# A change to a kernel

A Trainium2 kernel in raw Bass. Each change is traced through the code before it is run; then its result is given, and at the end why.

## The inputs

From the reference program:

~~~python
kernel_name = 'mk_xattn_ffn_d1_seqx_r8_5ba744'
~~~

The reference program's inputs, by name, type and shape:

~~~text
x: float32 [16, 256, 128]
ctx_768: float32 [16, 1601, 96]
L0_xattn_Wq: float32 [128, 1024]
L0_xattn_Wk: float32 [96, 1024]
L0_xattn_Wv: float32 [96, 1024]
L0_xattn_Wo: float32 [1024, 128]
L0_xattn_bo: float32 [128]
L0_ffn_router_weight: float32 [32, 128]
L0_ffn_router_bias: float32 [32]
L0_ffn_gate_w: float32 [32, 64, 128]
L0_ffn_up_w: float32 [32, 64, 128]
L0_ffn_down_w: float32 [32, 128, 64]
L0_ffn_shared_gate_w: float32 [128, 128]
L0_ffn_shared_up_w: float32 [128, 128]
L0_ffn_shared_down_w: float32 [128, 128]
~~~

## The kernel

This version passes the check below. Parts that the changes do not touch are left out, as marked.

~~~python
from contextlib import ExitStack
import concourse.bass as bass
from concourse import mybir
ALU = mybir.AluOpType
ACT = mybir.ActivationFunctionType
AX = mybir.AxisListType
F32 = mybir.dt.float32
F32R = mybir.dt.float32r
I32 = mybir.dt.int32
P = 128
BANK = 512
TOP_K, N_EGROUP, TOPK_EGROUP, ROUTE_SCALE = 4, 4, 2, 2.5
EPS = 1e-5
BIG = 1e30
def xattn_moe(nc, x, ctx, Wq, Wk, Wv, Wo, bo, router_w, router_b, gate_w, up_w, down_w,
              sh_gate_w, sh_up_w, sh_down_w, out):
    B, NQ, D = x.shape
    _, NC, DC = ctx.shape
    INNER = Wq.shape[1]
    DH = 64
    H = INNER // DH
    E, EI, _ = gate_w.shape
    SCALE = float(DH) ** -0.5
    assert D == P and NQ == 2 * P and H == 16 and EI * 2 == P and sh_gate_w.shape[0] == P
    GH = 4
    GQ = GH * NQ
    NGB = H // GH
    NG = B * NGB
    FULL = NC // P
    TAIL = NC - FULL * P
    S = FULL + 1
    QT = 4
    SPAD = NGB * QT
    MAXW = 402
    DOUBLES = 4 * MAXW - NC
    NM = 4 * (GQ // P)
    T = B * NQ // P
    NCH = T // 4
    NP = E // 2 + 1
    YW = D + 1
    OW = DC + 1
    stack = ExitStack()
    with stack:
        def sb(where, name, shape, dt=F32):
            return where.enter_context(nc.sbuf_tensor(name, shape, dt))
        def sem(name):
            return stack.enter_context(nc.semaphore(name))
# ... lines 48 to 57 left out
        recip = sb(stack, "recip", [P, 2])
        att = ExitStack()
        xnT = sb(att, "xnT", [P, (B + 1) * NQ])
# ... lines 61 to 65 left out
        cT_hi = sb(att, "cT_hi", [OW, 2, SPAD * P], F32R)
        cT_lo = sb(att, "cT_lo", [DC, 2, SPAD * P], F32R)
        v_hi = sb(att, "v_hi", [P, 2, SPAD, OW], F32R)
        v_lo = sb(att, "v_lo", [P, 2, SPAD, OW], F32R)
        qT_hi = sb(att, "qT_hi", [OW, 2, GQ], F32R)
        qT_lo = sb(att, "qT_lo", [DC, 2, GQ], F32R)
        qT_max = sb(att, "qT_max", [DC, GQ], F32R)
# ... lines 73 to 75 left out
        oT = sb(att, "oT", [OW, GQ])
        with ExitStack() as early:
# ... lines 78 to 81 left out
            WT = sb(early, "WT", [P, 3, P])
        p_full = sb(att, "p_full", [P, 2, GQ])
        p_hi = sb(att, "p_hi", [P, 4, GQ], F32R)
        p_lo = sb(att, "p_lo", [P, 4, GQ], F32R)
# ... lines 86 to 117 left out
        st = stack.enter_context(nc.psum_tensor("st", [P, 2, 2, BANK], F32))
        op = stack.enter_context(nc.psum_tensor("op", [P, 2, BANK], F32))
        side = stack.enter_context(nc.psum_tensor("side", [P, 2, BANK], F32))
# ... lines 121 to 124 left out
        s_set = sem("buffers_preset")
# ... lines 126 to 135 left out
        s_abk = sem("weight_products_kept")
        s_As = sem("A_staged")
        s_cs = sem("context_staged")
        s_fill = sem("side_job_made")
        s_drain = sem("side_job_used")
        s_ch = sem("context_hi_kept")
        s_v = sem("values_split")
        s_qh = sem("queries_hi_kept")
        s_mc = sem("maxima_combined")
        s_ml = sem("maxima_row_landed")
        s_qk = sem("scores_made")
        s_ex = sem("probabilities_made")
        s_lo = sem("probabilities_lo_kept")
        s_pv = sem("output_accumulated")
        s_oe = sem("output_kept")
# ... lines 151 to 172 left out
        x_tok = x.rearrange("b (q p) d -> p (b q) d", p=P)
        out_tok = out.rearrange("b (q p) d -> p (b q) d", p=P)
        both = lambda t: t.rearrange("p a b -> p (a b)")
        J_Q, J_C, J_M = 0, 2, 3
        J_Y = [J_M + NM, J_M + NM + 1, J_M + NM + 3, J_M + NM + 4]
        J_T = J_M + NM + 2
        JOBS = J_T + 3
        J0_Q, J0_M, J0_T = NGB, NGB + 2, NGB + 2 + NM
        JOBS0 = J0_T + 1
        assert JOBS % 2 == 0
        def bank0(j):
            return side[:, j % 2, :]
        def bank(j):
            return side[:, (JOBS0 + j) % 2, :]
        a_ps, b_ps = (side[:, 1, :], op[:, 1, :]), (op[:, 0, :], st[:, 0, 1, :])
        def rows(s):
            return P if s < FULL else TAIL
        def groups(eng, body, before=None):
            with eng.Fori(0, B // 2) as bb:
                for par in range(2):
                    if before:
                        before(eng.snap(bb * 2 + par), bb, par)
                    with eng.Fori(0, NGB) as i:
                        body(eng.snap(bb * (2 * NGB) + (par * NGB) + i), bb * 2 + par, i, par)
        wturns = []
        hi_kept, lo_kept = 0, 1
        for lo in range(0, 3 * NP, 4):
            hi = min(lo + 4, 3 * NP)
# ... lines 201 to 204 left out
        def after_attention(eng):
            eng.wait_ge(s_drain, JOBS0 + JOBS * NG + GH)
            eng.wait_ge(s_v, NG + NGB)
            eng.wait_ge(s_As, NG + 1)
            eng.wait_ge(s_ml, 16 * NG + 16)
            for par in range(2):
                eng.wait_ge(s_nat[par], 48 * (B // 2 + 1))
        block = stack.enter_context(nc.Block())
        @block.sync
        def _(sp):
            sp.dma_start(x1[:, 2:T + 2, :], x_tok).then_inc(s_x, 16)
            def load_context(batch, par):
                src = ctx[batch, 0:FULL * P, :].rearrange("(p t) d -> p t d", t=FULL)
                sp.dma_start(nat[:, par, 0:FULL, :], src).then_inc(s_nat[par], 16)
                sp.dma_start(nat[0:TAIL, par, FULL, :], ctx[batch, FULL * P:NC, :]).then_inc(s_nat[par], 16)
                sp.dma_start(nat[TAIL:TAIL + DOUBLES, par, FULL, :],
                             ctx[batch, 0:DOUBLES, :]).then_inc(s_nat[par], 16)
            sp.wait_ge(s_set, 1)
            load_context(0, 0)
            sp.dma_start(Wq_sb[:, :], Wq).then_inc(s_w, 16)
            sp.dma_start(Wk_sb[:, :], Wk).then_inc(s_w, 16)
            sp.dma_start(Wv_sb[:, :], Wv).then_inc(s_w, 16)
            sp.dma_start(Wo_sb[:, :, :], Wo.rearrange("(c p) n -> p c n", p=P)).then_inc(s_w, 16)
            sp.dma_start(bo_rows[:, :], bo.rearrange("(a d) -> a d", a=1).to_broadcast([P, D])).then_inc(s_w, 16)
            load_context(1, 1)
            def send_max_row(used, slot):
                sp.wait_ge(s_drain, used)
                sp.dma_start(qT_hi[DC:OW, slot, :].bitcast(F32).rearrange("o (a b) -> o a b", b=P),
                             m_row[:, :].bitcast(F32)).then_inc(s_ml, 16)
            send_max_row(JOBS0, 0)
            def before(b, bb, par):
                sp.wait_ge(s_v, b * NGB + NGB)
                sp.wait_ge(s_cs, b * NGB + NGB)
                load_context((bb * 2 + (par + 2)) % B, par)
            def body(G, b, i, par):
                send_max_row(G * JOBS + (JOBS0 + J_T + 1), (i + 1) % 2)
            groups(sp, body, before)
            after_attention(sp)
            for k, (w, shared) in enumerate(((gate_w, sh_gate_w), (up_w, sh_up_w))):
                for two in range(2):
                    src = w.rearrange("(c t) i h -> t i c h", t=2)[two]
                    sp.dma_start(w_nat[two * EI:(two + 1) * EI, k, 0:NP - 1, :], src).then_inc(s_mw, 16)
                sp.dma_start(w_nat[:, k, NP - 1, :], shared).then_inc(s_mw, 16)
            sp.dma_start(w_nat[:, 2, 0:NP - 1, :].rearrange("p c (t i) -> p (c t) i", t=2),
                         down_w.rearrange("e h i -> h e i")).then_inc(s_mw, 16)
            sp.dma_start(w_nat[:, 2, NP - 1, :], sh_down_w).then_inc(s_mw, 16)
            sp.dma_start(rw_nat[:, :], router_w).then_inc(s_mw, 16)
            sp.dma_start(rb_rows[:, :], router_b.rearrange("(a e) -> a e", a=1).to_broadcast([P, E])).then_inc(s_mw, 16)
            with sp.Fori(0, NCH) as c:
                sp.wait_ge(s_fin, c + 2)
                sp.dma_start(out_tok[:, bass.ds(c * 4, 4), :], x1[:, bass.ds(c * 4 + 2, 4), :]).then_inc(s_out, 16)
            sp.wait_ge(s_out, 16 * NCH)
        @block.gpsimd
        def _(pool):
            steps = [0]
            def link(ins):
                steps[0] += 1
                ins.then_inc(s_plink, 1)
                pool.wait_ge(s_plink, steps[0])
            link(pool.memset(ident[:, :], 0.0))
            pool.affine_select(out=ident[:, :], in_=ident[:, :], compare_op=ALU.not_equal, fill=1.0,
                               base=0, pattern=[[-1, P]], channel_multiplier=1).then_inc(s_id, 1)
            pool.wait_ge(s_id, 1)
            def stage_A(g):
                pool.tensor_copy(A_stage[:, :, :], A_all[:, bass.ds(g * GH, GH), :]).then_inc(s_As, 1)
            def stage_context(i, par):
                pool.tensor_copy(c_stage[:, :, :], nat[:, par, bass.ds(i * QT, QT), :]).then_inc(s_cs, 1)
            def split_values(count, i, par):
                tiles = bass.ds(i * QT, QT)
                pool.tensor_copy(v_hi[:, par, tiles, 0:DC], nat[:, par, tiles, :]).then_inc(s_vh, 1)
                pool.wait_ge(s_vh, count + 1)
                pool.tensor_tensor(v_lo[:, par, tiles, 0:DC], nat[:, par, tiles, :],
                                   v_hi[:, par, tiles, 0:DC].bitcast(F32), ALU.subtract).then_inc(s_v, 1)
            pool.wait_ge(s_nat[0], 48)
            for i in range(NGB):
                if i:
                    pool.wait_ge(s_fill, i)
                stage_context(i, 0)
                split_values(i, i, 0)
            pool.wait_ge(s_abk, H // 2)
            stage_A(0)
            pool.wait_ge(s_fill, J0_Q + 2)
            def body(G, b, i, par):
                pool.wait_ge(s_fill, G * JOBS + (JOBS0 - JOBS + J_C + 1))
                stage_A((i + 1) % NGB)
                pool.wait_ge(s_nat[1 - par], (b // 2) * 48 + 48 * (par + 1))
                stage_context(i, 1 - par)
                pool.wait_ge(s_oe, G + 1)
                split_values(G + NGB, i, 1 - par)
            groups(pool, body)
            after_attention(pool)
            link(pool.memset(sel_plain[:, :, :], 0.0))
            pick = sel_plain[:, :, :].rearrange("p c (t i) -> p c t i", t=2)
            for base in (0, -E):
                link(pool.affine_select(out=pick, in_=pick, compare_op=ALU.not_equal, fill=1.0, base=base,
                                        pattern=[[-2, E // 2], [-1, 2], [0, EI]], channel_multiplier=1))
            pool.tensor_copy(sel[:, :, :], sel_plain[:, :, :]).then_inc(s_mp, 1)
            link(pool.iota(turn_i[:, :], pattern=[[-1, E]], base=E, channel_multiplier=0))
            pool.tensor_copy(turn[:, :], turn_i[:, :]).then_inc(s_mp, 1)
            pool.memset(w_cat[:, :, 2 * E:P], 0.0).then_inc(s_mp, 1)
        @block.tensor
        def _(pe):
            pe.sem_inc(s_xt, 1)
            pe.sem_inc(s_lg, 1)
            pe.wait_ge(s_id, 1)
            def turn_tokens(count):
                for u in range(2):
                    k = count + u
                    pe.wait_ge(s_xn, k + 1)
                    if u == 0:
                        pe.wait_ge(s_xT, count + 1)
                    for t in range(4):
                        mm = pe.transpose(st[:, u, 0, t * P:(t + 1) * P], xn[:, u, t, :], ident[:, :])
                    mm.then_inc(s_xt, 1)
            with pe.Fori(0, NCH // 2) as k:
                turn_tokens(k * 2)
            pe.wait_ge(s_w, 80)
            for c in range(H // 2):
# ... lines 323 to 330 left out
                for j in range(2):
                    r = slice(j * DH, (j + 1) * DH)
                    pe.matmul(a_ps[j][:, 0:DC], WT[r, 0, :], WT[r, 1, 0:DC], start=True, stop=True)
                    mm = pe.matmul(b_ps[j][0:DC, 0:P], WT[r, 2, 0:DC], Wo_sb[r, c, :], start=True, stop=True)
                mm.then_inc(s_ab, 1)
            pe.wait_ge(s_abk, H // 2)
            def turn_context(where, count):
                pe.wait_ge(s_cs, count)
                for t in range(QT):
                    mm = pe.transpose(where[0:DC, t * P:(t + 1) * P], c_stage[:, t, :], ident[:, :])
                mm.then_inc(s_fill, 1)
            def project_queries(where, k, batch):
                for h in range(2):
                    mm = pe.matmul(where[0:DC, h * NQ:(h + 1) * NQ], A_stage[:, 2 * k + h, :],
                                   xnT[:, bass.ds(batch * NQ, NQ)], start=True, stop=True)
                mm.then_inc(s_fill, 1)
            def max_scores(where, k, par):
                pe.matmul(where[:, 0:MAXW], qT_max[:, (k // 4) * P:(k // 4 + 1) * P],
                          cT_hi[0:DC, par, (k % 4) * MAXW:(k % 4 + 1) * MAXW],
                          start=True, stop=True).then_inc(s_fill, 1)
            def turn_maxima(where, g):
                pe.wait_ge(s_mc, g + 1)
                pe.transpose(where[0:NM // 4, 0:P], m_neg[:, :], ident[:, :]).then_inc(s_fill, 1)
            def bank_free0(j):
                pe.wait_ge(s_drain, j - 1)
            for i in range(NGB):
                if i >= 2:
                    bank_free0(i)
                turn_context(bank0(i), i + 1)
            pe.wait_ge(s_set, 11)
            pe.wait_ge(s_xT, NCH + 1)
            pe.wait_ge(s_As, 1)
            for k in range(2):
                bank_free0(J0_Q + k)
                project_queries(bank0(J0_Q + k), k, 0)
            pe.wait_ge(s_qh, 4)
            for k in range(NM):
                bank_free0(J0_M + k)
                max_scores(bank0(J0_M + k), k, 0)
            bank_free0(J0_T)
            turn_maxima(bank0(J0_T), 0)
            def scores(G, s, i, par):
                m = rows(s)
                keys = slice(s * P, s * P + m)
                for j in range(2):
                    cols = slice(j * BANK, (j + 1) * BANK)
                    o = st[0:m, s % 2, j, :]
                    pe.matmul(o, cT_hi[:, par, keys], qT_hi[:, i % 2, cols], start=True, stop=False)
                    pe.matmul(o, cT_hi[0:DC, par, keys], qT_lo[:, i % 2, cols], start=False, stop=False)
                    mm = pe.matmul(o, cT_lo[:, par, keys], qT_hi[0:DC, i % 2, cols], start=False, stop=True)
                mm.then_inc(s_qk, 1)
            def weigh(s, par):
                m = rows(s)
                for j in range(2):
                    cols = slice(j * BANK, (j + 1) * BANK)
                    o = op[0:OW, j, :]
                    pe.matmul(o, v_hi[0:m, par, s, :], p_hi[0:m, s % 4, cols], start=(s == 0), stop=False)
                    pe.matmul(o, v_hi[0:m, par, s, :], p_lo[0:m, s % 4, cols], start=False, stop=False)
                    mm = pe.matmul(o, v_lo[0:m, par, s, :], p_hi[0:m, s % 4, cols], start=False,
                                   stop=(s == S - 1))
                mm.then_inc(s_pv, 1)
            def project_head(where, h, g):
                for q in range(2):
                    at = h * NQ + q * P
                    mm = pe.matmul(where[:, q * YW:(q + 1) * YW], oT[:, at:at + P],
                                   B_all[:, g * GH + h, :], start=True, stop=True)
                mm.then_inc(s_fill, 1)
            def body(G, b, i, par):
                n = pe.snap(G * S)
                jobs = pe.snap(G * JOBS + JOBS0)
                def bank_free(j):
                    pe.wait_ge(s_drain, jobs + (j - 1))
                def qk(s):
                    if s == 0:
                        pe.wait_ge(s_ml, G * 16 + 16)
                    elif s >= 2:
                        pe.wait_ge(s_ex, n + (s - 1))
                    scores(G, s, i, par)
                def pv(s):
                    if s == 0:
                        pe.wait_ge(s_v, b * NGB + NGB)
                        pe.wait_ge(s_oe, G + 1)
                    pe.wait_ge(s_lo, n + (s + 1))
                    weigh(s, par)
                def queries(k):
                    bank_free(J_Q + k)
                    if k == 0:
                        pe.wait_ge(s_As, G + 2)
                    project_queries(bank(J_Q + k), k, b + (i + 1) // NGB)
                next_par = (par + (i + 1) // NGB) % 2
                made = [0]
                def maxima(count):
                    if made[0] == 0:
                        pe.wait_ge(s_qh, G * 4 + 8)
                    for _ in range(count):
                        k = made[0]
                        bank_free(J_M + k)
                        max_scores(bank(J_M + k), k, next_par)
                        made[0] += 1
                def head(h):
                    bank_free(J_Y[h])
                    project_head(bank(J_Y[h]), h, (i + (NGB - 1)) % NGB)
                qk(0)
                qk(1)
                queries(0)
                qk(2)
                queries(1)
                pv(0)
                qk(3)
                bank_free(J_C)
                turn_context(bank(J_C), G + (NGB + 1))
                pv(1)
                maxima(2)
                for s in range(4, 11):
                    qk(s)
                    maxima(2)
                    pv(s - 2)
                    maxima(2)
                qk(11)
                maxima(2)
                pv(9)
                head(0)
                qk(12)
                head(1)
                pv(10)
                bank_free(J_T)
                turn_maxima(bank(J_T), G + 1)
                pv(11)
                head(2)
                head(3)
                pv(12)
            groups(pe, body)
            pe.wait_ge(s_oe, NG + 1)
            for h in range(GH):
                pe.wait_ge(s_drain, JOBS0 + JOBS * NG + h - 1)
                project_head(bank(h), h, NGB - 1)
            after_attention(pe)
# ... lines 468 to 495 left out
            with pe.Fori(0, NCH) as c:
                n = pe.snap(c * NP)
                chunk = bass.ds(c * BANK, BANK)
                def three(o, k, p):
                    pe.matmul(o, gu_hi[:, k, p, :], x2T_hi[:, chunk], start=True, stop=False)
                    pe.matmul(o, gu_hi[:, k, p, :], x2T_lo[:, chunk], start=False, stop=False)
                    return pe.matmul(o, gu_lo[:, k, p, :], x2T_hi[:, chunk], start=False, stop=True)
                def down(p):
                    pe.wait_ge(s_hd, n + (p + 1))
                    if p == 0:
                        pe.wait_ge(s_fin, c + 1)
                    for t in range(4):
                        mm = pe.matmul(op[:, 0, t * P:(t + 1) * P], hid[:, p % 3, t * P:(t + 1) * P],
                                       dT[:, p, :], start=(p == 0 and t == 0), stop=(p == NP - 1),
                                       skip_group_check=True)
                    mm.then_inc(s_dn, 1)
                for p in range(NP):
# ... lines 513 to 518 left out
                    if p < NP - 1:
                        mm = pe.matmul(rep_ps[:, p % 2, :], sel[:, p, :], wT[:, chunk], start=True, stop=True)
                    mm.then_inc(s_up, 1)
                    if p >= 1:
                        down(p - 1)
                down(NP - 1)
        @block.scalar
        def _(act):
            act.sem_inc(s_xT, 1)
            act.sem_inc(s_oe, 1)
            act.sem_inc(s_ls, 1)
            act.wait_ge(s_var, 1)
            act.activation(std[:, :], var[:, :], ACT.Sqrt).then_inc(s_std, 1)
            with act.Fori(0, NCH // 2) as k:
                for u in range(2):
                    act.wait_ge(s_xt, k * 2 + (u + 2))
                    act.activation(xnT[:, bass.ds(k * (2 * BANK) + u * BANK, BANK)], st[:, u, 0, :],
                                   ACT.Copy).then_inc(s_xT, 1)
            def context_hi(where, i, par):
                act.activation(cT_hi[0:DC, par, bass.ds(i * BANK, BANK)], where[0:DC, :],
                               ACT.Copy).then_inc(s_ch, 1)
            def queries_hi(where, k, slot):
                cols = slice(k * BANK, (k + 1) * BANK)
                act.activation(qT_max[:, cols], where[0:DC, :], ACT.Copy).then_inc(s_qh, 1)
                act.activation(qT_hi[0:DC, slot, cols], where[0:DC, :], ACT.Copy).then_inc(s_qh, 1)
            act.wait_ge(s_set, 11)
            for i in range(NGB):
                act.wait_ge(s_fill, i + 1)
                context_hi(bank0(i), i, 0)
            for k in range(2):
                act.wait_ge(s_fill, J0_Q + k + 1)
                queries_hi(bank0(J0_Q + k), k, 0)
            act.preload_act_table(ACT.Exp)
            def body(G, b, i, par):
                n = act.snap(G * S)
                jobs = act.snap(G * JOBS + JOBS0)
                def exp(s):
                    m = rows(s)
                    act.wait_ge(s_qk, n + (s + 1))
                    if s >= 2:
                        act.wait_ge(s_lo, n + (s - 1))
                    act.activation(p_full[0:m, s % 2, :], both(st[0:m, s % 2]), ACT.Exp, scale=SCALE)
                    if s >= 4:
                        act.wait_ge(s_pv, n + (s - 3))
                    act.activation(p_hi[0:m, s % 4, :], both(st[0:m, s % 2]), ACT.Exp,
                                   scale=SCALE).then_inc(s_ex, 1)
                def queries(k):
                    act.wait_ge(s_fill, jobs + (J_Q + k + 1))
                    queries_hi(bank(J_Q + k), k, (i + 1) % 2)
                exp(0)
                exp(1)
                queries(0)
                exp(2)
                queries(1)
                exp(3)
                act.wait_ge(s_fill, jobs + (J_C + 1))
                context_hi(bank(J_C), i, 1 - par)
                for s in range(4, S):
                    exp(s)
                act.wait_ge(s_pv, n + S)
                act.activation(oT[:, :], both(op[0:OW]), ACT.Copy).then_inc(s_oe, 1)
            groups(act, body)
            after_attention(act)
            act.wait_ge(s_var, 2)
            act.activation(std[:, :], var[:, :], ACT.Sqrt).then_inc(s_std, 1)
            for j, (lo, cut, hi, _, _) in enumerate(wturns):
# ... lines 585 to 587 left out
                if cut > lo:
                    act.activation(gu[:, lo:cut, :], src[:, 0:cut - lo, :], ACT.Copy).then_inc(s_kh, 1)
                if hi > cut:
                    act.activation(dT[:, cut - 2 * NP:hi - 2 * NP, :], src[:, cut - lo:hi - lo, :],
                                   ACT.Copy).then_inc(s_kh, 1)
            with act.Fori(0, NCH // 2) as k:
                for u in range(2):
# ... lines 595 to 599 left out
                for u in range(2):
                    act.wait_ge(s_lg, k * 2 + (u + 2))
                    act.activation(score[:, bass.ds(k * 8 + u * 4, 4), :],
                                   side[:, 0, 0:4 * E].rearrange("p (a b) -> p a b", b=E),
                                   ACT.Exp, scale=-1.0).then_inc(s_ls, 1)
            for c in range(NCH):
                act.wait_ge(s_wf, c + 1)
                act.activation(wT[:, c * BANK:(c + 1) * BANK], side[:, 1, :], ACT.Copy).then_inc(s_wk, 1)
            with act.Fori(0, NCH) as c:
                n = act.snap(c * NP)
                for p in range(NP):
                    act.wait_ge(s_ga, n + (p + 1))
                    if p >= 2:
                        act.wait_ge(s_hd, n + (p - 1))
                    act.activation(act_g[:, p % 2, :], st[:, 0, p % 2, :], ACT.Silu).then_inc(s_si, 1)
        @block.vector
        def _(dve):
            dve.sem_inc(s_fin, 1)
            steps = [0]
            def link(ins):
                steps[0] += 1
                ins.then_inc(s_link, 1)
                dve.wait_ge(s_link, steps[0])
            def layernorm_stats(base, count):
                with dve.Fori(0, T) as t:
                    dve.bn_stats(stats[:, t, :], x1[:, t + 2, :]).then_inc(s_st, 1)
                dve.wait_ge(s_st, T * count)
                me, m2e, mo, m2o = (stats[:, :, j] for j in (1, 2, 4, 5))
                link(dve.tensor_tensor(mean[:, :], me, mo, ALU.add))
# ... lines 629 to 633 left out
                dve.scalar_tensor_tensor(var[:, :], dif[:, :], 0.25, var[:, :], ALU.mult,
                                         ALU.add).then_inc(s_var, 1)
                dve.wait_ge(s_std, count)
                link(dve.reciprocal(rstd[:, :], std[:, :]))
            def normalise(k, u, base):
                dve.wait_ge(s_xt, k * 2 + (base + 1))
                for t in range(4):
                    tile = k * 8 + (u * 4 + t)
                    ins = dve.tensor_scalar(xn[:, u, t, :], x1[:, tile + 2, :], mean[:, bass.ds(tile, 1)],
                                            rstd[:, bass.ds(tile, 1)], ALU.subtract, ALU.mult)
                ins.then_inc(s_xn, 1)
            for k, (ap, value) in enumerate((
                    (nat[:, :, :, :], 0.0), (B_all[DC:OW, :, :], 0.0), (cT_hi[DC:OW, :, :].bitcast(F32), 1.0),
                    (v_hi[:, :, :, DC:OW].bitcast(F32), 1.0), (v_lo[:, :, :, DC:OW].bitcast(F32), 0.0),
                    (xnT[:, B * NQ:(B + 1) * NQ], 0.0), (oT[0:DC, :], 0.0), (oT[DC:OW, :], 1.0),
                    (x1[:, 0:2, :], 0.0), (B_all[0:DC, :, D:YW], 0.0))):
                dve.memset(ap, value).then_inc(s_set, 1)
            dve.wait_ge(s_set, 2)
            dve.memset(B_all[DC:OW, :, D:YW], 1.0).then_inc(s_set, 1)
            dve.wait_ge(s_x, 16)
            layernorm_stats(0, 1)
# ... lines 655 to 661 left out
            for c in range(H // 2):
                dve.wait_ge(s_wt, c + 1)
                dve.tensor_copy(WT[:, 0, :], side[:, 0, 0:P])
                dve.tensor_copy(WT[:, 1, 0:DC], side[:, 0, P:P + DC])
                dve.tensor_copy(WT[:, 2, 0:DC], side[:, 0, 2 * P:2 * P + DC]).then_inc(s_wT, 1)
                if c == 0:
                    dve.wait_ge(s_set, 11)
                dve.wait_ge(s_ab, c + 1)
                for j in range(2):
                    dve.tensor_copy(A_all[:, 2 * c + j, :], a_ps[j][:, 0:DC])
                    ins = dve.tensor_copy(B_all[0:DC, 2 * c + j, 0:D], b_ps[j][0:DC, 0:P])
                ins.then_inc(s_abk, 1)
            def context_lo(where, count, i, par):
                dve.wait_ge(s_ch, count)
                cols = bass.ds(i * BANK, BANK)
                dve.tensor_tensor(cT_lo[:, par, cols], where[0:DC, :],
                                  cT_hi[0:DC, par, cols].bitcast(F32), ALU.subtract).then_inc(s_drain, 1)
            def queries_lo(where, count, k, slot):
                dve.wait_ge(s_qh, count)
                cols = slice(k * BANK, (k + 1) * BANK)
                dve.tensor_tensor(qT_lo[:, slot, cols], where[0:DC, :],
                                  qT_max[:, cols].bitcast(F32), ALU.subtract).then_inc(s_drain, 1)
            def reduce_max(where, filled, k):
                dve.wait_ge(s_fill, filled)
                dve.tensor_reduce(m_part[:, k:k + 1], where[:, 0:MAXW], AX.X, ALU.max).then_inc(s_drain, 1)
            def combine_max(reduced):
                dve.wait_ge(s_drain, reduced)
                dve.tensor_reduce(m_neg[:, :], m_part[:, :].rearrange("p (a b) -> p a b", b=4), AX.X,
                                  ALU.max, negate=True).then_inc(s_mc, 1)
            def keep_max_rows(where, filled):
                dve.wait_ge(s_fill, filled)
                dve.tensor_copy(m_row[:, :], where[0:NM // 4, 0:P]).then_inc(s_drain, 1)
            def add_head(where, filled, count, batch1):
                dve.wait_ge(s_fill, filled)
                ys = where[:, 0:2 * YW].rearrange("p (q y) -> p q y", q=2)
                dve.reciprocal(recip[:, :].rearrange("p (q y) -> p q y", q=2), ys[:, :, D:YW]).then_inc(s_rc, 1)
                dve.wait_ge(s_rc, count)
                for q in range(2):
                    tile = batch1 * 2 + q
                    ins = dve.scalar_tensor_tensor(x1[:, tile, :], ys[:, q, 0:D], recip[:, q:q + 1],
                                                   x1[:, tile, :], ALU.mult, ALU.add)
                ins.then_inc(s_drain, 1)
            for i in range(NGB):
                context_lo(bank0(i), i + 1, i, 0)
# ... lines 706 to 708 left out
                reduce_max(bank0(J0_M + k), J0_M + k + 1, k)
            combine_max(J0_M + NM)
            keep_max_rows(bank0(J0_T), J0_T + 1)
            def body(G, b, i, par):
                n = dve.snap(G * S)
                jobs = dve.snap(G * JOBS + JOBS0)
                batch1 = b + (i + (NGB - 1)) // NGB
                def lo(s):
                    m = rows(s)
                    dve.wait_ge(s_ex, n + (s + 1))
                    dve.tensor_tensor(p_lo[0:m, s % 4, :], p_full[0:m, s % 2, :],
                                      p_hi[0:m, s % 4, :].bitcast(F32), ALU.subtract).then_inc(s_lo, 1)
                made = [0]
                def maxima(count):
                    for _ in range(count):
                        k = made[0]
                        reduce_max(bank(J_M + k), jobs + (J_M + k + 1), k)
                        made[0] += 1
                def head(h):
                    dve.wait_ge(s_drain, jobs + J_Y[h])
                    add_head(bank(J_Y[h]), jobs + (J_Y[h] + 1), G * GH + (h + 1), batch1)
                lo(0)
                lo(1)
                queries_lo(bank(J_Q), G * 4 + 6, 0, (i + 1) % 2)
                lo(2)
                queries_lo(bank(J_Q + 1), G * 4 + 8, 1, (i + 1) % 2)
                context_lo(bank(J_C), G + (NGB + 1), i, 1 - par)
                maxima(2)
                for s in range(4, 11):
                    lo(s - 1)
                    maxima(4)
                lo(10)
                maxima(2)
                combine_max(jobs + (J_M + NM))
                head(0)
                head(1)
                lo(11)
                dve.wait_ge(s_ml, G * 16 + 16)
                keep_max_rows(bank(J_T), jobs + (J_T + 1))
                lo(12)
                head(2)
                head(3)
            groups(dve, body)
            for h in range(GH):
                dve.wait_ge(s_drain, JOBS0 + JOBS * NG + h)
                add_head(bank(h), JOBS0 + JOBS * NG + h + 1, NG * GH + h + 1, B)
            after_attention(dve)
# ... lines 756 to 781 left out
            EG = E // N_EGROUP
# ... lines 783 to 848 left out
_INS = ['x', 'ctx_768', 'L0_xattn_Wq', 'L0_xattn_Wk', 'L0_xattn_Wv', 'L0_xattn_Wo', 'L0_xattn_bo',
        'L0_ffn_router_weight', 'L0_ffn_router_bias', 'L0_ffn_gate_w', 'L0_ffn_up_w', 'L0_ffn_down_w',
        'L0_ffn_shared_gate_w', 'L0_ffn_shared_up_w', 'L0_ffn_shared_down_w']
def kernel(**inputs):
# ... lines 853 to 857 left out
    for name in _INS:
        a = np.ascontiguousarray(inputs[name])
        arrays[f"in_{name}"] = a
        args.append(nc.dram_tensor(f"in_{name}", a.shape, mybir.dt.from_np(a.dtype), kind="ExternalInput").ap())
    out = nc.dram_tensor("out_x", inputs["x"].shape, F32, kind="ExternalOutput").ap()
# ... lines 863 to 866 left out
~~~

## The check

Each version is built for the chip and then run in the instruction-level simulator with its race detector on. The run must end, and the outputs must be finite and agree with the reference within bounds. A version can fail by a data race, a semaphore race, a deadlock, NaN or inf, wrong values, a read of memory that it has not written, or a refusal by the build. The simulator fills memory that was never written with NaN and refuses most reads of bytes that still belong to an earlier tile. The race detector takes semaphore waits and drains, with what follows from them, as order. Queue order serves between TensorE's matmuls and transposes, except in the row-tile case below; on another engine it does not order a compute instruction's write after an earlier compute instruction's read, whatever the distance. It also counts as data races, when nothing orders them, two engines on one PSUM bank and 32-partition quadrant, reads included; two matmuls from different row tiles of one tiling mode into one bank and quadrant; and two Pool instructions in which different Q7 cores both read or both write the same 16 partitions, the cores being counted from each operand's start partition. A wait on an engine's compute instruction covers its earlier compute instructions. Most reads of SBUF or PSUM bytes last written under another tensor's name are refused, padding included.

## Change 1, to the kernel above

~~~diff
--- before.py
+++ after.py
@@ -173,12 +173,16 @@
         x_tok = x.rearrange("b (q p) d -> p (b q) d", p=P)
         out_tok = out.rearrange("b (q p) d -> p (b q) d", p=P)
         both = lambda t: t.rearrange("p a b -> p (a b)")
-        J_Q, J_C, J_M = 0, 2, 3
-        J_Y = [J_M + NM, J_M + NM + 1, J_M + NM + 3, J_M + NM + 4]
-        J_T = J_M + NM + 2
-        JOBS = J_T + 3
-        J0_Q, J0_M, J0_T = NGB, NGB + 2, NGB + 2 + NM
-        JOBS0 = J0_T + 1
+        SLOTS = {2: ("MM", "MM"), 3: ("MM", "MM"), 4: ("MC", "MM"), 5: ("MM", "MM"), 6: ("MM", "MM"),
+                 7: ("MM", "MY"), 8: ("MM", "MY"), 9: ("MM", "MY"), 10: ("MM", "MMY"), 11: ("", "T"),
+                 12: ("", "QQ")}
+        order = "".join(a + b for a, b in SLOTS.values())
+        job_at = {kind: [j for j, o in enumerate(order) if o == kind] for kind in "MCYTQ"}
+        assert len(job_at["M"]) == NM
+        J_Q, J_C, J_M, J_T, J_Y = job_at["Q"], job_at["C"][0], job_at["M"], job_at["T"][0], job_at["Y"]
+        JOBS = len(order)
+        J0_Q, J0_M, J0_T, J0_Q1 = NGB, NGB + 2, NGB + 2 + NM, NGB + 3 + NM
+        JOBS0 = J0_Q1 + 2
         assert JOBS % 2 == 0
         def bank0(j):
             return side[:, j % 2, :]
@@ -187,13 +191,17 @@
         a_ps, b_ps = (side[:, 1, :], op[:, 1, :]), (op[:, 0, :], st[:, 0, 1, :])
         def rows(s):
             return P if s < FULL else TAIL
-        def groups(eng, body, before=None):
+        def slot(s):
+            return s % 3 if s < S - 1 else 3
+        def groups(eng, body, before=None, peel=0):
             with eng.Fori(0, B // 2) as bb:
                 for par in range(2):
                     if before:
                         before(eng.snap(bb * 2 + par), bb, par)
-                    with eng.Fori(0, NGB) as i:
+                    with eng.Fori(0, NGB - peel) as i:
                         body(eng.snap(bb * (2 * NGB) + (par * NGB) + i), bb * 2 + par, i, par)
+                    for i in range(NGB - peel, NGB):
+                        body(eng.snap(bb * (2 * NGB) + (par * NGB + i)), bb * 2 + par, i, par)
         wturns = []
         hi_kept, lo_kept = 0, 1
         for lo in range(0, 3 * NP, 4):
@@ -205,7 +213,7 @@
         def after_attention(eng):
             eng.wait_ge(s_drain, JOBS0 + JOBS * NG + GH)
             eng.wait_ge(s_v, NG + NGB)
-            eng.wait_ge(s_As, NG + 1)
+            eng.wait_ge(s_As, NG + 2)
             eng.wait_ge(s_ml, 16 * NG + 16)
             for par in range(2):
                 eng.wait_ge(s_nat[par], 48 * (B // 2 + 1))
@@ -231,7 +239,7 @@
                 sp.wait_ge(s_drain, used)
                 sp.dma_start(qT_hi[DC:OW, slot, :].bitcast(F32).rearrange("o (a b) -> o a b", b=P),
                              m_row[:, :].bitcast(F32)).then_inc(s_ml, 16)
-            send_max_row(JOBS0, 0)
+            send_max_row(J0_T + 1, 0)
             def before(b, bb, par):
                 sp.wait_ge(s_v, b * NGB + NGB)
                 sp.wait_ge(s_cs, b * NGB + NGB)
@@ -284,11 +292,12 @@
             pool.wait_ge(s_abk, H // 2)
             stage_A(0)
             pool.wait_ge(s_fill, J0_Q + 2)
+            stage_A(1)
             def body(G, b, i, par):
-                pool.wait_ge(s_fill, G * JOBS + (JOBS0 - JOBS + J_C + 1))
-                stage_A((i + 1) % NGB)
+                pool.wait_ge(s_fill, G * JOBS + JOBS0)
                 pool.wait_ge(s_nat[1 - par], (b // 2) * 48 + 48 * (par + 1))
                 stage_context(i, 1 - par)
+                stage_A((i + 2) % NGB)
                 pool.wait_ge(s_oe, G + 1)
                 split_values(G + NGB, i, 1 - par)
             groups(pool, body)
@@ -306,6 +315,7 @@
         def _(pe):
             pe.sem_inc(s_xt, 1)
             pe.sem_inc(s_lg, 1)
+            pe.sem_inc(s_pv, 1)
             pe.wait_ge(s_id, 1)
             def turn_tokens(count):
                 for u in range(2):
@@ -345,8 +355,9 @@
                                    xnT[:, bass.ds(batch * NQ, NQ)], start=True, stop=True)
                 mm.then_inc(s_fill, 1)
             def max_scores(where, k, par):
-                pe.matmul(where[:, 0:MAXW], qT_max[:, (k // 4) * P:(k // 4 + 1) * P],
-                          cT_hi[0:DC, par, (k % 4) * MAXW:(k % 4 + 1) * MAXW],
+                tile, part = k % (NM // 4), k // (NM // 4)
+                pe.matmul(where[:, 0:MAXW], qT_max[:, tile * P:(tile + 1) * P],
+                          cT_hi[0:DC, par, part * MAXW:(part + 1) * MAXW],
                           start=True, stop=True).then_inc(s_fill, 1)
             def turn_maxima(where, g):
                 pe.wait_ge(s_mc, g + 1)
@@ -369,7 +380,11 @@
                 max_scores(bank0(J0_M + k), k, 0)
             bank_free0(J0_T)
             turn_maxima(bank0(J0_T), 0)
-            def scores(G, s, i, par):
+            pe.wait_ge(s_As, 2)
+            for k in range(2):
+                bank_free0(J0_Q1 + k)
+                project_queries(bank0(J0_Q1 + k), k, 0)
+            def scores(s, i, par):
                 m = rows(s)
                 keys = slice(s * P, s * P + m)
                 for j in range(2):
@@ -384,9 +399,9 @@
                 for j in range(2):
                     cols = slice(j * BANK, (j + 1) * BANK)
                     o = op[0:OW, j, :]
-                    pe.matmul(o, v_hi[0:m, par, s, :], p_hi[0:m, s % 4, cols], start=(s == 0), stop=False)
-                    pe.matmul(o, v_hi[0:m, par, s, :], p_lo[0:m, s % 4, cols], start=False, stop=False)
-                    mm = pe.matmul(o, v_lo[0:m, par, s, :], p_hi[0:m, s % 4, cols], start=False,
+                    pe.matmul(o, v_hi[0:m, par, s, :], p_hi[0:m, slot(s), cols], start=(s == 0), stop=False)
+                    pe.matmul(o, v_hi[0:m, par, s, :], p_lo[0:m, slot(s), cols], start=False, stop=False)
+                    mm = pe.matmul(o, v_lo[0:m, par, s, :], p_hi[0:m, slot(s), cols], start=False,
                                    stop=(s == S - 1))
                 mm.then_inc(s_pv, 1)
             def project_head(where, h, g):
@@ -401,65 +416,51 @@
                 def bank_free(j):
                     pe.wait_ge(s_drain, jobs + (j - 1))
                 def qk(s):
-                    if s == 0:
-                        pe.wait_ge(s_ml, G * 16 + 16)
-                    elif s >= 2:
-                        pe.wait_ge(s_ex, n + (s - 1))
-                    scores(G, s, i, par)
+                    pe.wait_ge(s_ex, n + (s - 1))
+                    scores(s, i, par)
                 def pv(s):
                     if s == 0:
                         pe.wait_ge(s_v, b * NGB + NGB)
                         pe.wait_ge(s_oe, G + 1)
-                    pe.wait_ge(s_lo, n + (s + 1))
+                    pe.wait_ge(s_lo, n + (s + 2))
                     weigh(s, par)
-                def queries(k):
-                    bank_free(J_Q + k)
-                    if k == 0:
-                        pe.wait_ge(s_As, G + 2)
-                    project_queries(bank(J_Q + k), k, b + (i + 1) // NGB)
                 next_par = (par + (i + 1) // NGB) % 2
-                made = [0]
-                def maxima(count):
-                    if made[0] == 0:
-                        pe.wait_ge(s_qh, G * 4 + 8)
-                    for _ in range(count):
-                        k = made[0]
-                        bank_free(J_M + k)
-                        max_scores(bank(J_M + k), k, next_par)
-                        made[0] += 1
-                def head(h):
-                    bank_free(J_Y[h])
-                    project_head(bank(J_Y[h]), h, (i + (NGB - 1)) % NGB)
-                qk(0)
-                qk(1)
-                queries(0)
-                qk(2)
-                queries(1)
-                pv(0)
-                qk(3)
-                bank_free(J_C)
-                turn_context(bank(J_C), G + (NGB + 1))
-                pv(1)
-                maxima(2)
-                for s in range(4, 11):
-                    qk(s)
-                    maxima(2)
-                    pv(s - 2)
-                    maxima(2)
-                qk(11)
-                maxima(2)
-                pv(9)
-                head(0)
-                qk(12)
-                head(1)
-                pv(10)
-                bank_free(J_T)
-                turn_maxima(bank(J_T), G + 1)
-                pv(11)
-                head(2)
-                head(3)
-                pv(12)
-            groups(pe, body)
+                made = dict.fromkeys("MCYTQ", 0)
+                def side_jobs(kinds):
+                    for kind in kinds:
+                        k = made[kind]
+                        j = job_at[kind][k]
+                        made[kind] += 1
+                        pe.wait_ge(s_drain, jobs + (j - 1))
+                        if kind == "M":
+                            if k == 0:
+                                pe.wait_ge(s_qh, G * 4 + 8)
+                            max_scores(bank(j), k, next_par)
+                        elif kind == "C":
+                            turn_context(bank(j), G + (NGB + 1))
+                        elif kind == "Y":
+                            project_head(bank(j), k, (i + (NGB - 1)) % NGB)
+                        elif kind == "T":
+                            turn_maxima(bank(j), G + 1)
+                        else:
+                            if k == 0:
+                                pe.wait_ge(s_As, G + 3)
+                            project_queries(bank(j), k, b + (i + 2) // NGB)
+                for t in range(2, S):
+                    qk(t)
+                    side_jobs(SLOTS[t][0])
+                    pv(t - 2)
+                    side_jobs(SLOTS[t][1])
+                pv(S - 2)
+                pe.wait_ge(s_ml, G * 16 + 32)
+                pe.wait_ge(s_ex, n + S)
+                scores(0, (i + 1) % 2, next_par)
+                pv(S - 1)
+                scores(1, (i + 1) % 2, next_par)
+            pe.wait_ge(s_ml, 16)
+            scores(0, 0, 0)
+            scores(1, 0, 0)
+            groups(pe, body, peel=1)
             pe.wait_ge(s_oe, NG + 1)
             for h in range(GH):
                 pe.wait_ge(s_drain, JOBS0 + JOBS * NG + h - 1)
@@ -525,7 +526,6 @@
         @block.scalar
         def _(act):
             act.sem_inc(s_xT, 1)
-            act.sem_inc(s_oe, 1)
             act.sem_inc(s_ls, 1)
             act.wait_ge(s_var, 1)
             act.activation(std[:, :], var[:, :], ACT.Sqrt).then_inc(s_std, 1)
@@ -548,36 +548,39 @@
             for k in range(2):
                 act.wait_ge(s_fill, J0_Q + k + 1)
                 queries_hi(bank0(J0_Q + k), k, 0)
+            for k in range(2):
+                act.wait_ge(s_fill, J0_Q1 + k + 1)
+                queries_hi(bank0(J0_Q1 + k), k, 1)
+            act.wait_ge(s_set, 12)
             act.preload_act_table(ACT.Exp)
+            def keep_output(steps):
+                act.wait_ge(s_pv, steps + 1)
+                act.activation(oT[:, :], both(op[0:OW]), ACT.Copy).then_inc(s_oe, 1)
             def body(G, b, i, par):
                 n = act.snap(G * S)
                 jobs = act.snap(G * JOBS + JOBS0)
                 def exp(s):
                     m = rows(s)
                     act.wait_ge(s_qk, n + (s + 1))
-                    if s >= 2:
-                        act.wait_ge(s_lo, n + (s - 1))
+                    if s != 1:
+                        act.wait_ge(s_lo, n + (max(s - 2, -1) + 2))
                     act.activation(p_full[0:m, s % 2, :], both(st[0:m, s % 2]), ACT.Exp, scale=SCALE)
-                    if s >= 4:
-                        act.wait_ge(s_pv, n + (s - 3))
-                    act.activation(p_hi[0:m, s % 4, :], both(st[0:m, s % 2]), ACT.Exp,
+                    if 3 <= s < S - 1:
+                        act.wait_ge(s_pv, n + (s - 1))
+                    act.activation(p_hi[0:m, slot(s), :], both(st[0:m, s % 2]), ACT.Exp,
                                    scale=SCALE).then_inc(s_ex, 1)
-                def queries(k):
-                    act.wait_ge(s_fill, jobs + (J_Q + k + 1))
-                    queries_hi(bank(J_Q + k), k, (i + 1) % 2)
                 exp(0)
-                exp(1)
-                queries(0)
-                exp(2)
-                queries(1)
-                exp(3)
-                act.wait_ge(s_fill, jobs + (J_C + 1))
-                context_hi(bank(J_C), i, 1 - par)
-                for s in range(4, S):
+                keep_output(n)
+                for s in range(1, S):
                     exp(s)
-                act.wait_ge(s_pv, n + S)
-                act.activation(oT[:, :], both(op[0:OW]), ACT.Copy).then_inc(s_oe, 1)
+                    if "C" in SLOTS.get(s + 1, ("",))[0]:
+                        act.wait_ge(s_fill, jobs + (J_C + 1))
+                        context_hi(bank(J_C), i, 1 - par)
+                for k in range(2):
+                    act.wait_ge(s_fill, jobs + (J_Q[k] + 1))
+                    queries_hi(bank(J_Q[k]), k, i % 2)
             groups(act, body)
+            keep_output(NG * S)
             after_attention(act)
             act.wait_ge(s_var, 2)
             act.activation(std[:, :], var[:, :], ACT.Sqrt).then_inc(s_std, 1)
@@ -614,6 +617,7 @@
                     act.activation(act_g[:, p % 2, :], st[:, 0, p % 2, :], ACT.Silu).then_inc(s_si, 1)
         @block.vector
         def _(dve):
+            dve.sem_inc(s_lo, 1)
             dve.sem_inc(s_fin, 1)
             steps = [0]
             def link(ins):
@@ -671,6 +675,8 @@
                     dve.tensor_copy(A_all[:, 2 * c + j, :], a_ps[j][:, 0:DC])
                     ins = dve.tensor_copy(B_all[0:DC, 2 * c + j, 0:D], b_ps[j][0:DC, 0:P])
                 ins.then_inc(s_abk, 1)
+            dve.wait_ge(s_abk, H // 2)
+            dve.memset(op[0:OW, :, :], 0.0).then_inc(s_set, 1)
             def context_lo(where, count, i, par):
                 dve.wait_ge(s_ch, count)
                 cols = bass.ds(i * BANK, BANK)
@@ -683,6 +689,7 @@
                                   qT_max[:, cols].bitcast(F32), ALU.subtract).then_inc(s_drain, 1)
             def reduce_max(where, filled, k):
                 dve.wait_ge(s_fill, filled)
+                k = k % (NM // 4) * 4 + k // (NM // 4)
                 dve.tensor_reduce(m_part[:, k:k + 1], where[:, 0:MAXW], AX.X, ALU.max).then_inc(s_drain, 1)
             def combine_max(reduced):
                 dve.wait_ge(s_drain, reduced)
@@ -709,6 +716,8 @@
                 reduce_max(bank0(J0_M + k), J0_M + k + 1, k)
             combine_max(J0_M + NM)
             keep_max_rows(bank0(J0_T), J0_T + 1)
+            for k in range(2):
+                queries_lo(bank0(J0_Q1 + k), 2 * k + 6, k, 1)
             def body(G, b, i, par):
                 n = dve.snap(G * S)
                 jobs = dve.snap(G * JOBS + JOBS0)
@@ -716,38 +725,35 @@
                 def lo(s):
                     m = rows(s)
                     dve.wait_ge(s_ex, n + (s + 1))
-                    dve.tensor_tensor(p_lo[0:m, s % 4, :], p_full[0:m, s % 2, :],
-                                      p_hi[0:m, s % 4, :].bitcast(F32), ALU.subtract).then_inc(s_lo, 1)
-                made = [0]
-                def maxima(count):
-                    for _ in range(count):
-                        k = made[0]
-                        reduce_max(bank(J_M + k), jobs + (J_M + k + 1), k)
-                        made[0] += 1
-                def head(h):
-                    dve.wait_ge(s_drain, jobs + J_Y[h])
-                    add_head(bank(J_Y[h]), jobs + (J_Y[h] + 1), G * GH + (h + 1), batch1)
+                    dve.tensor_tensor(p_lo[0:m, slot(s), :], p_full[0:m, s % 2, :],
+                                      p_hi[0:m, slot(s), :].bitcast(F32), ALU.subtract).then_inc(s_lo, 1)
+                made = dict.fromkeys("MCYTQ", 0)
+                def side_jobs(kinds):
+                    for kind in kinds:
+                        k = made[kind]
+                        j = job_at[kind][k]
+                        made[kind] += 1
+                        filled = jobs + (j + 1)
+                        if kind == "M":
+                            reduce_max(bank(j), filled, k)
+                            if k == NM - 1:
+                                combine_max(filled)
+                        elif kind == "C":
+                            context_lo(bank(j), G + (NGB + 1), i, 1 - par)
+                        elif kind == "Y":
+                            dve.wait_ge(s_drain, jobs + j)
+                            add_head(bank(j), filled, G * GH + (k + 1), batch1)
+                        elif kind == "T":
+                            dve.wait_ge(s_ml, G * 16 + 16)
+                            keep_max_rows(bank(j), filled)
+                        else:
+                            queries_lo(bank(j), G * 4 + (10 + 2 * k), k, i % 2)
                 lo(0)
-                lo(1)
-                queries_lo(bank(J_Q), G * 4 + 6, 0, (i + 1) % 2)
-                lo(2)
-                queries_lo(bank(J_Q + 1), G * 4 + 8, 1, (i + 1) % 2)
-                context_lo(bank(J_C), G + (NGB + 1), i, 1 - par)
-                maxima(2)
-                for s in range(4, 11):
-                    lo(s - 1)
-                    maxima(4)
-                lo(10)
-                maxima(2)
-                combine_max(jobs + (J_M + NM))
-                head(0)
-                head(1)
-                lo(11)
-                dve.wait_ge(s_ml, G * 16 + 16)
-                keep_max_rows(bank(J_T), jobs + (J_T + 1))
-                lo(12)
-                head(2)
-                head(3)
+                for t in range(2, S):
+                    lo(t - 1)
+                    if t == S - 1:
+                        lo(t)
+                    side_jobs(SLOTS[t][0] + SLOTS[t][1])
             groups(dve, body)
             for h in range(GH):
                 dve.wait_ge(s_drain, JOBS0 + JOBS * NG + h)
~~~

### Trace

**Step 1, the hunks in order.**
- Job table: `SLOTS`, `job_at`, `J_*`, `JOBS`, `J0_Q1` and `JOBS0` set the `side` bank parity and the `s_fill`/`s_drain` counts.
- `slot(s)` remaps the four `p_hi`/`p_lo` slots. `groups(..., peel)` unrolls the last group of a batch, for PE only.
- `after_attention`: `s_As` goes to NG + 2. SP: the first max row goes after drain `J0_T + 1`.
- Pool: `stage_A(1)` is added, then `stage_A((i + 2) % NGB)`, behind `s_fill >= G * JOBS + JOBS0`.
- PE: `sem_inc(s_pv, 1)`; maxima reordered tile first; a second query prologue; scores 0 and 1 of the next group issued early; new waits.
- ACT: initial `s_oe` increment removed; `keep_output` runs after `exp(0)`; queries move to the group's end; `s_set` 12.
- DVE: `sem_inc(s_lo, 1)`; `memset(op[0:OW, :, :], 0.0)`; `m_part` permutation; new job order.

**Step 2, job counts.** NM is 4 * 8 = 32. Slots 2 to 10 hold 4+4+3+4+4+3+3+3+4 = 32 M. With C, four Y, T and QQ, `JOBS` is 40, which is even. C is job 9, Y are 23, 27, 31, 36, T is 37 and Q are 38, 39. `J0_Q1` is 39 and `JOBS0` 41. PE waits for `jobs + j - 1` drains, so the previous user of bank `(41 + j) % 2` has drained. DVE walks the same string, and the M31 drain is `jobs + 36`, the value `combine_max` waits for. The counts agree.

**Step 3, queries.** Does the Q job for group G+2 overwrite `qT_hi[:, i % 2]` while group G's scores read it? ACT waits for the Q fill, which PE issues after `qk(12)`. The Trainium skill's TensorE page says matmuls complete in program order, so the fill covers `qk(12)` and every M reading `qT_max`. The prologue gives `s_qh` 8; M waits for `G * 4 + 8`, and Q's DVE side waits for `G * 4 + 10` and 12. These match two increments per half. `s_As` is 2 before group 0, and Q waits for `G + 3`. Pool's restaging waits until every job of the previous group is filled. The last batch index is B, inside `xnT`'s B + 1 blocks. Closed.

**Step 4, max row.** Prologue row: drain 39 = `J0_T + 1`, with `m_row` written by then. In the loop SP waits for `jobs + 38`, T's drain. DVE waits for `s_ml >= G * 16 + 16` before rewriting `m_row`. The early `scores(0, ...)` waits for `G * 16 + 32`, which is the row for group G+1. Closed.

**Step 5, context order.** In the group i = 3, M reads parity 1 - par while C writes columns 1536 on. M of k < 24 reads parts 0 to 2, at most column 1205, written by earlier groups. Nine M precede C; k >= 24 comes much later, after waits that cover C's drain, and `context_lo` itself waited for `s_ch`. The `m_part` column `k % 8 * 4 + k // 8` agrees with the `b=4` view. Closed.

**Step 6, score banks and probability slots.** `qk(s)` waits for `s_ex >= n + s - 1`, so exp(s-2) is done. The early scores wait for `n + S`, so both `st` halves are free. `exp(0)` waits for `s_lo >= n + 1`: with the initial 1, all earlier `lo` calls. `exp(s)` for s >= 2 waits for `n + s`, which is lo(s-2). For s = 3 to 11, `s_pv >= n + s - 1` is pv(s-3), the last reader of `s % 3`. Slots 0 to 2 cross a group boundary: scores(0) follows pv(11), so `s_qk >= n + 1` covers 9 to 11. Slot 3 at s = 12: scores(1) follows the former pv(12), so exp(1)'s wait covers it. `lo` follows `s_ex`, hence the same readers. Closed.

**Step 7, progress.** Group 0: scores 0 and 1 precede the loop; exp(0) needs `s_lo` 1, already given. `keep_output(0)` needs `s_pv` 1, also given. exp(1) follows; lo(0) and lo(1) let pv(0) run. exp(3) needs pv(0). ACT takes C after exp(3), and DVE takes it after lo(3). At t = 12 DVE runs lo(11), lo(12), then QQ, while PE runs qk(12), pv(10), QQ. ACT reaches Q after exp(12), needing only what was issued. No cycle appears.

**Step 8, who writes `op` before the first copy.** ACT's first `keep_output` reads `op[0:OW]` before any pv. DVE waits for `s_abk`, memsets it, and raises `s_set` to 12; ACT waits for 12. The memory is written and ordered; a 4-byte VectorE write to PSUM is legal. pv(0) waits for `s_oe >= G + 1`, so it does not meet the copy. `oT` readers of the former group are covered by `s_qk`. No race here.

**Step 9, what values does that copy carry?** The presets give `oT[0:DC, :]` 0.0 and `oT[DC:OW, :]` 1.0. `B_all[DC:OW, :, D:YW]` is 1.0 and `B_all[0:DC, :, D:YW]` is 0.0, so column D of a projected head equals oT's row DC. Before the change group 0's heads read the preset, with no copy first, and the denominator was 1. Now ACT in group 0 executes `act.activation(oT[:, :], both(op[0:OW]), ACT.Copy)` after exp(0), with all of `op[0:OW]` zero, row DC included. The preset 1.0 is overwritten by 0.0.

**Step 10, can group 0's heads read the preset instead?** Job 23, Y0, is issued after pv(0), which waited for `s_oe >= 1`. The initial `s_oe` increment is gone, so only this copy supplies it. The zero is therefore read on every schedule. `ys[:, :, D:YW]` is 0 * 0 sums plus 0 * 1 = 0, and `dve.reciprocal(recip...)` gives inf. `scalar_tensor_tensor(x1[:, tile, :], ys[:, q, 0:D], recip[:, q:q + 1], ...)` multiplies 0 by inf, which is NaN.

**Step 11, does it reach the output?** At G = 0, `batch1` is `0 + 3 // 4` = 0, so tiles 0 and 1 of `x1` get it: the padding tiles. Layernorm and the output use `t + 2` and `c * 4 + 2`. The next groups of batch 0, i = 1 to 3, have `batch1` 1 and write tiles 2 and 3 with real denominators. The final output need not carry the NaN, but `recip` and `x1` hold non-finite values on the way.

**Step 12, remaining places.** `after_attention` expects NG + 2 stagings, matching two plus NG. The final `keep_output(NG * S)` makes `s_oe` NG + 1, which PE awaits. Pool's value split waits for `s_oe >= G + 1`, meaning all former pv are done. The omitted `layernorm_stats` lines do not bear on this.

**Step 13, weighing.** Ordering, counts and slots hold on the printed lines. The one certain fault is the zero denominator in group 0's four dummy heads: a reciprocal of 0, then 0 * inf, during the first group. The forecast is a non-finite value on the way. The remaining doubt is whether the check looks at values confined to padding tiles.

Verdict before the run: it produces NaN or inf (chance of passing: 10 in 100).

### Result

The version produced NaN or inf.

~~~text
NonfiniteError: recip has 128 nonfinite elements, 100%
~~~

## Trying a fix

Steps 9 to 11 found this fault: the 128 nonfinite elements of `recip`, 100%, fit one column written by a reciprocal of the zero denominator. Row DC of `op` must hold a nonzero finite value before group 0's copy; seeding it in the memset keeps the new copy order.

~~~diff
--- before.py
+++ after.py
@@ -677,5 +677,5 @@
                 ins.then_inc(s_abk, 1)
             dve.wait_ge(s_abk, H // 2)
-            dve.memset(op[0:OW, :, :], 0.0).then_inc(s_set, 1)
+            dve.memset(op[0:OW, :, :], 1.0).then_inc(s_set, 1)
             def context_lo(where, count, i, par):
                 dve.wait_ge(s_ch, count)
~~~

With ones in `op[0:OW]`, group 0's denominators are 0 * 1 sums plus 1 * 1, so `recip` is 1. The numerators become finite sums of `B_all` columns and reach only padding tiles 0 and 1 of `x1`; pv(0) starts with `start=True` and overwrites the seed. No count, wait or address changes. The remaining risk is a race or a wrong value that the early stop hid, though the counts and slots agree on the printed lines. Chance of passing: 87 in 100.

The patched version passed the check.

The run confirms that the seed of ones removes the nonfinite `recip`; the patched version was not run on a chip. It cures the fault for the check, adds no order and gives up no overlap. Seeding row DC with 1.0 and the rows below it with 0.0 would also have kept the dummy numerators zero. The reciprocal writes both columns of `recip`, so the 128 elements of the message, 100%, likely count one `recip[:, q:q + 1]` operand of the next instruction.

## Why change 1 failed

The deciding rule is the code's arithmetic: a copy that feeds a reciprocal needs a nonzero denominator row on its first trip too. Before the change the copy ended each group, and the initial `s_oe` increment let group 0's heads read the preset 1.0 in `oT[DC:OW, :]`. By the printed lines the bad values would go from `recip` only into the padding tiles, so the checker objects and a chip's output would likely be unharmed (not run).

On a chip. Only the checker objects to this; by the code and the pages no harm to the result on a chip follows (not run).

The trace in hindsight. Steps 9 and 10 decided it. Step 7 names more than is needed in "lo(0) and lo(1) let pv(0) run": `pv(0)` waits for `s_lo >= n + 2`, and with the initial 1 that is met by `lo(0)` alone. The absence of a cycle does not depend on it. The job numbers in step 2 recount correctly. The result settles step 13's doubt: the check stops at a nonfinite value in `recip`, although it serves only dummy heads. The patched version keeps the new schedule and passed, which supports the ordering claims in the simulator only.

To carry over. When a result copy moves from a group's end to the next group's start, compute what the first trip now copies over a preset, and follow it to any reciprocal, even where the result lands in padding.
